# Linear-recurrence mixing, top-two mixture-of-experts GELU layer, and row normalisation

A Trainium2 kernel in raw Bass, and a series of changes to it. Each change is traced through the code, then its result is given.

The first phase takes the input in chunks of 256 rows through a scan, an output projection, a residual add, a normalisation and the router logits, with `skewed` issuing each engine's stages at fixed lags. VectorE then turns the routing into slot indices and an `expert` entry for each of `NJ` tiles of 256 slots, while ScalarE and VectorE split the expert weights into fp16 high and low parts. In the tile phase GpSimd gathers rows, TensorE transposes and multiplies, ScalarE applies GELU and scales the result, VectorE copies and splits operands, and GpSimd scatter-adds into `xs_rows`. A last pass loads `xs_rows`, normalises each row and stores `out`. Each engine runs its own queue, and the named semaphores carry every order between queues and DMAs.

## The inputs

The reference program's inputs, by name, type and shape:

~~~text
L0_attn_x: float32 [8, 512, 256]
L0_attn_a: float32 [256]
L0_attn_b: float32 [256]
L0_attn_w_out: float32 [256, 256]
L0_attn_b_out: float32 [256]
L0_ffn_router_w: float32 [8, 256]
L0_ffn_w1: float32 [8, 256, 1024]
L0_ffn_w2: float32 [8, 1024, 256]
~~~

## The kernel

This version passes the check below. Parts that the changes do not touch are left out, as marked.

~~~python
from contextlib import ExitStack
import concourse.bass as bass
from concourse import mybir
F32 = mybir.dt.float32
F16 = mybir.dt.float16
BF16 = mybir.dt.bfloat16
I32 = mybir.dt.int32
U32 = mybir.dt.uint32
ALU = mybir.AluOpType
ACT = mybir.ActivationFunctionType
AX = mybir.AxisListType
P = 128
EPS = 1e-5
XS = 2048.0
S_TOP = 16384.0
def later(c, ring=2):
    return not isinstance(c, int) or c >= ring
def skewed(eng, n, stages, first=0, unroll=2):
    looped = [s for s in stages if s[0] is not None]
    deepest = max(lag for lag, _ in looped)
    lo = max(deepest + 2, first)
    lo += -lo % unroll
    hi = n - (n - lo) % unroll
    def straight(steps):
        for s in steps:
            for lag, stage in stages:
                if lag is None:
                    if s < first:
                        stage(s)
                elif 0 <= s - lag < n:
                    stage(s - lag, (s - lag) % unroll, (s - lag) // unroll)
    straight(range(lo))
    with eng.Fori(lo // unroll, hi // unroll) as i:
        for v in range(unroll):
            for lag, stage in looped:
                stage(i * unroll + (v - lag), (v - lag) % unroll, i + (v - lag) // unroll)
    straight(range(hi, n + deepest))
def build(nc, x, a, b, w_out, b_out, router_w, w1, w2, out, xh_rows, xs_rows, w_rows):
    B, S, D = x.shape
    E, _, H = w1.shape
    N = B * S
    NT = N // P
    DC = D // P
    HC = H // P
    K = 2
    CT = 2
    CH = CT * P
    NCH = N // CH
    RING = 4
    SUB = 2
    SL = SUB * P
    NJ = (K * N - E) // SL + E
    NQ = NJ * SUB
    FT = 4
    NF = NT // FT
    NH = NT // 2 * K
    WE = DC * H
    assert S == 2 * CH == FT * P and WE == HC * D == RING * CT * D and DC == 2 and NT * E <= 512
    x_c = x.rearrange("b (h k p) d -> (b h) p k d", h=2, p=P)
    out_f = out.rearrange("b (k p) d -> b p k d", p=P)
    xh_c = xh_rows.rearrange("(c k p) n -> c p k n", k=CT, p=P)
    xs_c = xs_rows[0:N, :].rearrange("(c k p) n -> c p k n", k=CT, p=P)
    xs_f = xs_rows[0:N, :].rearrange("(c k p) n -> c p k n", k=FT, p=P)
    w_c = [w1.rearrange("e (c p) h -> e p c h", p=P), w2.rearrange("e (c p) n -> e p c n", p=P)]
    with ExitStack() as ctx:
        def sb(name, shape, dt):
            return ctx.enter_context(nc.sbuf_tensor(name, shape, dt))
        def sem(name):
            return ctx.enter_context(nc.semaphore(name))
        def pair(name, n=2):
            return [sem(f"{name}{u}") for u in range(n)]
        bank = [ctx.enter_context(nc.psum_tensor(f"bank{i}", [P, 512], F32)) for i in range(8)]
        wbuf = [sb(f"wbuf{m}", [P, E + 1, WE], F32) for m in range(2)]
# ... lines 74 to 76 left out
        def w16(m, e, off, n):
            return wpart[m][:, bass.ds(e * (2 * WE) + off, n)]
        ident = sb("ident", [P, P], F32)
        ident16 = sb("ident16", [P, P], F16)
# ... lines 81 to 85 left out
        code = sb("code", [P, 2, NH], F16)
        iota_j = sb("iota_j", [P, NJ, E], F32)
        dump = sb("dump", [P, NQ], F32)
        one_e = sb("one_e", [P, E], F32)
        ab = sb("ab", [P, 2, DC], F32)
# ... lines 91 to 100 left out
        def part(shape, dt=F32):
            words = 1
            for d in shape:
                words *= d
            words = words * (1 if dt == F32 else 0.5)
            v = arena[:, int(taken[0]):int(taken[0] + words)]
            taken[0] += words
            assert taken[0] <= 9216
            v = v if dt == F32 else v.bitcast(dt)
            names = "abcd"[:len(shape)]
            return v.rearrange(f"p ({' '.join(names)}) -> p {' '.join(names)}", **dict(zip(names, shape)))
        def parts(shape, dt=F32):
            return [part(shape, dt) for _ in range(2)]
        def ring(name, shape, dt):
            return [sb(f"{name}{u}", shape, dt) for u in range(2)]
        xin, xpb, xs = ([v[:, r] for r in range(RING)] for v in rows[:3])
        xhl = [rows[3][:, r].rearrange("p k d -> p (k d)").bitcast(F16).rearrange("p (k d) -> p k d", k=CT)
# ... lines 118 to 135 left out
        uny = sb("uny", [P, 1], F32)
        def rt(name, shape=(P, NT, E), dt=F32):
            return sb(name, list(shape), dt)
        ex, pr = rt("ex"), rt("pr")
        eq, oh1, oh2 = rt("eq"), rt("oh1"), rt("oh2")
        mx, sm, rs = rt("mx", (P, NT)), rt("sm", (P, NT)), rt("rs", (P, NT))
        p1, p2, k1 = rt("p1", (P, NT)), rt("p2", (P, NT)), rt("k1", (P, NT))
        wab = rt("wab", (P, K, NT))
        both = rt("both", (P, E, NT), F16)
        ptot, incl, slot = rt("ptot", (P, E, NT)), rt("incl", (P, E, NT)), rt("slot", (P, E, NT))
        cnt, nt, endt, base = rt("cnt", (P, E)), rt("nt", (P, E)), rt("endt", (P, E)), rt("base", (P, E))
        sl = rt("sl", (P, K, NT))
        sli, slr_i, slj_i = (rt(n, (P, K, NT), I32) for n in ("sli", "slr_i", "slj_i"))
        slr, slj = rt("slr", (P, NT * K), F16), rt("slj", (P, NT * K), F16)
        past = rt("past", (1, NJ, E))
        expf = rt("expf", (1, NJ))
        expert = rt("expert", (1, NJ + 1), I32)
        v0, vs, va, vneg, vk = (rt(n, (P, NQ)) for n in ("v0", "vs", "va", "vneg", "vk"))
        tok = rt("tok", (P, NQ))
        idx = rt("idx", (P, 3, NQ), U32)
        wabT = rt("wabT", (K * NT, P))
        taken[0] = 0
        row1h = parts([P, NH], F16)
        iota_r = part([P, NH], F16)
        col1h = parts([NQ, NH], F16)
        taken[0] = 0
        xg = parts([SUB, 2 * D], F16)
        xgT = parts([2 * DC, SL], F16)
        g = part([4, 512])
        hh = parts([HC, SL], F16)
        hl = parts([HC, SL], F16)
# ... lines 167 to 204 left out
        w1_loaded = sem("w1_loaded")
        w2_loaded = pair("w2_loaded")
        sq_done = sem("sq_done")
        sqa_done = sem("sqa_done")
# ... lines 209 to 219 left out
        place_done = sem("place_done")
        route_ready = sem("route_ready")
        ix_ready = sem("ix_ready")
        iw_ready = sem("iw_ready")
# ... lines 224 to 228 left out
        w_stored = sem("w_stored")
        dump_ready = sem("dump_ready")
        xg_loaded = pair("xg_loaded")
        xgT_done = sem("xgT_done")
        xgT_ready = sem("xgT_ready")
        up_done = sem("up_done")
        gelu_done = sem("gelu_done")
        hh_done = sem("hh_done")
        h_ready = sem("h_ready")
        down_done = sem("down_done")
        ys_ready = sem("ys_ready")
        y_added = sem("y_added")
        f_loaded = pair("f_loaded")
        f_stat = sem("f_stat")
        f_mv = sem("f_mv")
        f_std = sem("f_std")
        f_rstd = sem("f_rstd")
        f_shift = sem("f_shift")
        f_out = sem("f_out")
        f_stored = pair("f_stored")
        def apart(eng, semaphore, value):
            eng.wait_ge(semaphore, value)
            eng.sem_inc(passed, 1)
        passed = sem("passed")
        block = ctx.enter_context(nc.Block())
        @block.sync
        def _(sp):
            def load_x(c, u, quarter):
                if later(c, RING):
                    sp.wait_ge(xT_done, c - 3)
                    apart(sp, xpb_done, c - 3)
                sp.dma_start(xin[u], x_c[bass.ds(c, 1)].rearrange("a p k d -> (a p) k d")
                             ).then_inc(x_loaded[u], 16)
            def load_matrix(m, e, loaded):
                place = wbuf[m][:, bass.ds(e + 1, 1), :].rearrange("p a (c n) -> p (a c) n", c=w_c[m].shape[2])
                sp.dma_start(place, w_c[m][bass.ds(e, 1)].rearrange("a p c n -> (a p) c n")
                             ).then_inc(loaded, 16)
            def load_w1(c, u, quarter):
                if u % 2 == 0:
                    e = quarter * 2 + u // 2
                    if later(e, 1):
                        apart(sp, w1_loaded, 16 * e)
                    load_matrix(0, e, w1_loaded)
            def load_w2(e):
                if e >= 2:
                    sp.wait_ge(w2_loaded[e % 2], 16 * (e // 2))
                load_matrix(1, e, w2_loaded[e % 2])
            skewed(sp, NCH, [(0, load_x), (4, load_w1)], unroll=RING)
            for e in range(E // 2):
                load_w2(e)
            sp.wait_ge(xT_done, NCH)
            sp.wait_ge(xpb_done, NCH)
            load_w2(4)
            sp.wait_ge(add_done, NCH)
            load_w2(5)
            sp.wait_ge(t2_done, NCH)
            sp.wait_ge(lo_done, NCH)
            for r in range(RING):
                sp.wait_ge(xs_stored[r], 16 * (NCH // RING))
            load_w2(6)
            for r in range(RING):
                sp.wait_ge(xh_stored[r], 16 * (NCH // RING))
            load_w2(7)
            sp.wait_ge(wabT_ready, 1)
            sp.dma_start(w_rows.rearrange("(n p) o -> n (p o)", p=P), wabT[:, :]).then_inc(w_stored, 16)
            def load_f(c, u, half):
                if later(c):
                    apart(sp, f_loaded[u], 16 * half)
                sp.dma_start(rf[:, bass.ds(c * FT, FT), :], xs_f[bass.ds(c, 1)].rearrange("a p k n -> (a p) k n")
                             ).then_inc(f_loaded[u], 16)
            def store_f(c, u, half):
                apart(sp, f_out, c + 1)
                if later(c):
                    apart(sp, f_stored[u], 16 * half)
                sp.dma_start(out_f[bass.ds(c, 1)].rearrange("a p k d -> (a p) k d"),
                             of[:, bass.ds(c * FT, FT), :]).then_inc(f_stored[u], 16)
            sp.wait_ge(y_added, 16 * NQ)
            skewed(sp, NF, [(0, load_f)])
            skewed(sp, NF, [(0, store_f)])
            for u in range(2):
                sp.wait_ge(f_stored[u], 16 * (NF // 2))
        @block.gpsimd
        def _(pool):
            made = [0]
            def fill(ins):
                made[0] += 1
                ins.then_inc(iota_made, 1)
                pool.wait_ge(iota_made, made[0])
            nc.gpsimd.memset(ones_ch, 1.0)
            nc.gpsimd.memset(eps1[:, :], EPS / XS ** 2)
# ... lines 319 to 328 left out
            nc.gpsimd.iota(tile_k[:, :, :], pattern=[[0, E], [SL, NT // 2]], base=0, channel_multiplier=0, **loose)
            nc.gpsimd.iota(iota_j[:, :, :], pattern=[[1, NJ], [0, E]], base=0, channel_multiplier=0, **loose)
            nc.gpsimd.iota(dump[:, :], pattern=[[0, NJ], [P, SUB]], base=N, channel_multiplier=1, **loose)
            nc.gpsimd.iota(code[:, 0, :], pattern=[[P, NT // 2], [0, K]], base=1, channel_multiplier=1, **loose)
            nc.gpsimd.iota(code[:, 1, :], pattern=[[-P, NT // 2], [0, K]], base=-1, channel_multiplier=-1, **loose)
# ... lines 334 to 336 left out
            def residual(c, u, quarter):
                pool.wait_ge(x_loaded[u], 16 * (quarter + 1))
                if later(c, RING):
                    pool.wait_ge(add_done, c - 3)
                nc.gpsimd.tensor_tensor(xpb[u], xin[u], bout, ALU.add).then_inc(xpb_done, 1)
            def low_part(c, u, quarter):
                pool.wait_ge(hi_done, c + 1)
                nc.gpsimd.tensor_tensor(xhl[u][:, :, D:2 * D], xs[u], xhl[u][:, :, 0:D], ALU.subtract
                                        ).then_inc(lo_done, 1)
            pool.wait_ge(small_loaded, 16 * 6)
            skewed(pool, NCH, [(0, residual), (4, low_part)], unroll=RING)
            loose = dict(allow_small_or_imprecise_dtypes=True)
            nc.gpsimd.iota(iota_r, pattern=[[1, P], [0, NH]], base=0, channel_multiplier=0, **loose
                           ).then_inc(consts_made, 1)
            pool.wait_ge(sqa_done, 1)
            nc.gpsimd.partition_all_reduce(sqa[:, :], sqm[:, :], P, bass.bass_isa.ReduceOp.max
                                           ).then_inc(sqa_done, 1)
            def column(idxs, kind, j, copied):
                nc.gpsimd.tensor_copy(idxs[:, :], idx[:, kind, bass.ds(j * SUB, SUB)]).then_inc(copied, 1)
                apart(pool, copied, j + 1)
            def gather(j, u, half):
                if later(j):
                    apart(pool, xg_loaded[u], 32 * half)
                column(ix[u], 0, j, ix_ready)
                if later(j):
                    apart(pool, xgT_done, j - 1)
                for q in range(SUB):
                    nc.gpsimd.indirect_dma_start(
                        out=xg[u][:, q, :], out_offset=None, in_=xh_rows,
                        in_offset=bass.IndirectOffsetOnAxis(ap=ix[u][:, q:q + 1], axis=0)
                        ).then_inc(xg_loaded[u], 16)
            def gather_w(j, u, half):
                if isinstance(j, int) and j == 0:
                    pool.wait_ge(w_stored, 16)
                if later(j):
                    apart(pool, wsl_loaded[u], 32 * half)
                column(iw[u], 1, j, iw_ready)
                if later(j):
                    apart(pool, ys_ready, SUB * (j - 1))
                for q in range(SUB):
                    nc.gpsimd.indirect_dma_start(
                        out=wsl[u][:, q:q + 1], out_offset=None, in_=w_rows,
                        in_offset=bass.IndirectOffsetOnAxis(ap=iw[u][:, q:q + 1], axis=0)
                        ).then_inc(wsl_loaded[u], 16)
            def scatter(j, u, half):
                if not isinstance(j, int) or j >= 1:
                    apart(pool, y_added, 32 * j)
                column(iy[u], 2, j, iy_ready)
                apart(pool, ys_ready, SUB * (j + 1))
                for q in range(SUB):
                    nc.gpsimd.indirect_dma_start(
                        out=xs_rows, out_offset=bass.IndirectOffsetOnAxis(ap=iy[u][:, q:q + 1], axis=0),
                        in_=ys[u][:, q, :], in_offset=None, compute_op=ALU.add).then_inc(y_added, 16)
            for r in range(RING):
                pool.wait_ge(xh_stored[r], 16 * (NCH // RING))
                pool.wait_ge(xs_stored[r], 16 * (NCH // RING))
            pool.wait_ge(route_ready, 1)
            pool.wait_ge(dump_ready, 16)
            skewed(pool, NJ, [(0, gather), (3, scatter), (1, gather_w)])
        @block.tensor
        def _(pe):
            def transpose_x(c, u, quarter):
                pe.wait_ge(x_loaded[u], 16 * (quarter + 1))
                if later(c):
                    pe.wait_ge(bx_done, c - 1)
                for dc in range(DC):
                    for k in range(CT):
                        last = pe.transpose(bank[u % 2][:, dc * CH + k * P:dc * CH + (k + 1) * P],
                                            xin[u][:, k, dc * P:(dc + 1) * P], ident[:, :])
                last.then_inc(xT_done, 1)
            def project(c, r, quarter):
                u = r % 2
                pe.wait_ge(scan_done, c + 1)
                if later(c):
                    pe.wait_ge(add_done, c - 1)
                for k in range(CT):
                    for dc in range(DC):
                        last = pe.matmul(bank[2 + u][:, k * D:(k + 1) * D], y[u][:, dc, k * P:(k + 1) * P],
                                         woT[:, dc, :], start=(dc == 0), stop=(dc == DC - 1))
                last.then_inc(proj_done, 1)
            def transpose_xs(c, u, quarter):
                pe.wait_ge(norm_done, c + 1)
                if later(c):
                    pe.wait_ge(xsT_done, c - 1)
                for dc in range(DC):
                    for k in range(CT):
                        last = pe.transpose(bank[4 + u % 2][:, dc * CH + k * P:dc * CH + (k + 1) * P],
                                            xs[u][:, k, dc * P:(dc + 1) * P], ident[:, :])
                last.then_inc(t2_done, 1)
            def logits(c, r, quarter):
                u = r % 2
                pe.wait_ge(xsT_done, c + 1)
                for k in range(CT):
                    for dc in range(DC):
                        last = pe.matmul(bank[6][:, bass.ds((c * CT + k) * E, E)],
                                         xsT[u][:, dc * CH + k * P:dc * CH + (k + 1) * P],
                                         rwT[:, dc, :], start=(dc == 0), stop=(dc == DC - 1))
                last.then_inc(logit_done, 1)
# ... lines 435 to 459 left out
            def transpose_g(j, u, half):
                pe.wait_ge(xg_loaded[u], 32 * (half + 1))
                if later(j):
                    pe.wait_ge(xgT_ready, j - 1)
                t16 = bank[4 + u][:, :].bitcast(F16)
                for q in range(2 * DC):
                    for k in range(SUB):
                        last = pe.transpose(t16[:, q * SL + k * P:q * SL + (k + 1) * P],
                                            xg[u][:, k, q * P:(q + 1) * P], ident16[:, :])
                last.then_inc(xgT_done, 1)
            def up(j, u, half):
                e = pe.value_load(expert[0:1, bass.ds(j, 1)], min_val=0, max_val=E - 1)
                pe.wait_ge(w_ready, e * 2 + 2)
                if not isinstance(j, int) or j >= 1:
                    pe.wait_ge(gelu_done, 4 * j)
                pe.wait_ge(xgT_ready, j + 1)
                for hc in range(HC):
# ... lines 477 to 484 left out
                    if hc % 2 == 1:
                        last.then_inc(up_done, 1)
            def down(j, u, half):
                e = pe.value_load(expert[0:1, bass.ds(j, 1)], min_val=0, max_val=E - 1)
                if not isinstance(j, int) or j >= 1:
                    pe.wait_ge(ys_ready, SUB * j)
                for hc in range(HC):
                    if hc % 2 == 0:
                        pe.wait_ge(h_ready, 4 * j + hc // 2 + 1)
                    w_hi = w16(1, e, hc * D, D)
                    w_lo = w16(1, e, WE + hc * D, D)
                    for q in range(SUB):
                        c = slice(q * P, (q + 1) * P)
                        o = bank[6 + q][:, 0:D]
                        pe.matmul(o, hh[u][:, hc, c], w_hi, start=(hc == 0), stop=False)
                        pe.matmul(o, hh[u][:, hc, c], w_lo, start=False, stop=False)
                        last = pe.matmul(o, hl[u][:, hc, c], w_hi, start=False, stop=(hc == HC - 1))
                last.then_inc(down_done, 1)
            pe.wait_ge(route_ready, 1)
            skewed(pe, NJ, [(0, transpose_g), (1, up), (2, down)])
        @block.scalar
        def _(act):
            def square(m, e, loaded, count):
                act.wait_ge(loaded, 16 * count)
                act.wait_ge(sq_done, m * E + e)
                act.activation(junk[:, :], wbuf[m][:, bass.ds(e + 1, 1), :].rearrange("p a n -> p (a n)"),
                               ACT.Square, accum_out=sq[:, m, bass.ds(e, 1)]).then_inc(sq_done, 1)
            def square_w1(c, u, quarter):
                if u % 2 == 0:
                    e = quarter * 2 + u // 2
                    square(0, e, w1_loaded, e + 1)
            def scale_b(c, r, quarter):
                u = r % 2
                act.wait_ge(xT_done, c + 1)
                if later(c):
                    act.wait_ge(scan_done, c - 1)
                for dc in range(DC):
                    last = act.activation(bx[u][:, dc, :], bank[u][:, dc * CH:(dc + 1) * CH], ACT.Copy,
                                          scale=ab[:, 1, dc:dc + 1])
                last.then_inc(bx_done, 1)
            def deviation(c, r, quarter):
                u = r % 2
                act.wait_ge(mv_done, c + 1)
                if later(c):
                    act.wait_ge(rstd_done, c - 1)
                act.activation(std[u][:, :], mv[u][:, :, 1], ACT.Sqrt, bias=eps1[:, 0:1], scale=XS ** -2
                               ).then_inc(std_done, 1)
            def high_part(c, u, quarter):
                act.wait_ge(norm_done, c + 1)
                if later(c, RING):
                    act.wait_ge(xh_stored[u], 16 * quarter)
                act.activation(xhl[u][:, :, 0:D], xs[u], ACT.Copy).then_inc(hi_done, 1)
            def store_x(c, u, quarter):
                act.wait_ge(norm_done, c + 1)
                act.dma_start(xs_c[bass.ds(c, 1)].rearrange("a p k n -> (a p) k n"), xs[u]
                              ).then_inc(xs_stored[u], 16)
                act.wait_ge(hi_done, c + 1)
                act.wait_ge(lo_done, c + 1)
                act.dma_start(xh_c[bass.ds(c, 1)].rearrange("a p k n -> (a p) k n"), xhl[u]
                              ).then_inc(xh_stored[u], 16)
            def copy_xsT(c, r, quarter):
                u = r % 2
                act.wait_ge(t2_done, c + 1)
                if later(c):
                    act.wait_ge(logit_done, c - 1)
                act.activation(xsT[u], bank[4 + u][:, :], ACT.Copy).then_inc(xsT_done, 1)
            with nc.allow_non_contiguous_dma(reason="two vectors, one element a partition"):
                act.dma_start(ab[:, 0, :], a.rearrange("(c p) -> p c", p=P)).then_inc(small_loaded, 16)
                act.dma_start(ab[:, 1, :], b.rearrange("(c p) -> p c", p=P)).then_inc(small_loaded, 16)
            act.dma_start(wo, w_out.rearrange("(c p) d -> p c d", p=P)).then_inc(small_loaded, 16)
            act.dma_start(rw, router_w).then_inc(small_loaded, 16)
            for k in range(CT):
                act.dma_start(bout[:, k, :], b_out.partition_broadcast(P)).then_inc(small_loaded, 16)
            act.wait_ge(small_loaded, 16 * 6)
            act.dma_start(xs_rows[N:N + SL, :].rearrange("(k p) n -> p k n", p=P), bout).then_inc(dump_ready, 16)
            act.activation(th[:, :], ab[:, 0, :], ACT.Tanh).then_inc(th_ready, 1)
            act.wait_ge(param_T, 1)
            act.activation(rwT[:, :, :].rearrange("p c e -> p (c e)"), bank[6][:, 0:DC * E], ACT.Copy)
            act.activation(woT[:, :, :].rearrange("p c e -> p (c e)"), bank[7][:, :], ACT.Copy
                           ).then_inc(param_ready, 1)
            act.wait_ge(consts_made, 1)
            skewed(act, NCH, [(3, deviation), (0, scale_b), (4, high_part), (4, copy_xsT), (5, store_x), (5, square_w1)], unroll=RING)
            square(1, 0, w2_loaded[0], 1)
            act.wait_ge(ex_in, 1)
            act.activation(ex[:, :, :], ex[:, :, :], ACT.Exp, scale=1.0 / XS).then_inc(ex_out, 1)
            for e in range(1, E):
                square(1, e, w2_loaded[e % 2], e // 2 + 1)
            act.wait_ge(sqa_done, 2)
            act.activation(top[:, :], sqa[:, :], ACT.Sqrt).then_inc(top_done, 1)
            act.wait_ge(scales_ready, 1)
            act.wait_ge(dump_ready, 16)
            def split_high(e):
                for m in range(2):
                    if e:
                        act.wait_ge(w_ready, 2 * (e - 1) + m + 1)
                    act.activation(w16(m, e, 0, WE), wbuf[m][:, e + 1, :], ACT.Copy, scale=ws[:, m:m + 1]
                                   ).then_inc(whi_done, 1)
            split_high(0)
            def gelu(j, u, half):
                for q in range(4):
                    act.wait_ge(up_done, 4 * j + q + 1)
                    if not isinstance(j, int) or j >= 1:
                        act.wait_ge(h_ready, 4 * (j - 1) + q + 1)
                    act.activation(g[:, q, :], bank[q][:, :], ACT.Gelu, scale=unz[:, 0:1]
                                   ).then_inc(gelu_done, 1)
            def copy_y(j, u, half):
                act.wait_ge(down_done, j + 1)
                act.wait_ge(wsl_loaded[u], 32 * (half + 1))
                if later(j):
                    act.wait_ge(y_added, 32 * (j - 1))
                for q in range(SUB):
                    act.activation(ys[u][:, q, :], bank[6 + q][:, 0:D], ACT.Copy, scale=wsl[u][:, q:q + 1]
                                   ).then_inc(ys_ready, 1)
            split_high(1)
            skewed(act, NJ, [(0, gelu), (None, lambda s: split_high(s + 2)), (1, copy_y)], first=E - 2)
            def f_deviation(c, u, half):
                act.wait_ge(f_mv, c + 1)
                if later(c):
                    act.wait_ge(f_rstd, c - 1)
                act.activation(fstd[u][:, :], fmv[u][:, :, 1], ACT.Sqrt, bias=eps2[:, 0:1]).then_inc(f_std, 1)
            def f_apply(c, u, half):
                apart(act, f_shift, c + 1)
                for k in range(FT):
                    last = act.activation(of[:, bass.ds(c * FT + k, 1), :].rearrange("p t d -> p (t d)"),
                                          rf[:, bass.ds(c * FT + k, 1), :].rearrange("p t d -> p (t d)"),
                                          ACT.Identity, bias=fshift[u][:, k:k + 1], scale=frstd[u][:, k:k + 1])
                last.then_inc(f_out, 1)
            skewed(act, NF, [(0, f_deviation), (1, f_apply)])
        @block.vector
        def _(dve):
            def scan(c, r, quarter):
                u = r % 2
                dve.wait_ge(bx_done, c + 1)
                if later(c):
                    dve.wait_ge(proj_done, c - 1)
                if u == 1:
                    dve.wait_ge(scan_done, c)
                for dc in range(DC):
                    last = dve.tensor_tensor_scan(
                        out=y[u][:, dc, :], data0=decay[:, dc, :], data1=bx[u][:, dc, :],
                        initial=0.0 if u == 0 else y[0][:, dc, CH - 1:CH], op0=ALU.mult, op1=ALU.add)
                last.then_inc(scan_done, 1)
            def add(c, r, quarter):
                u = r % 2
                dve.wait_ge(proj_done, c + 1)
                dve.wait_ge(xpb_done, c + 1)
                dve.tensor_tensor(res[u][:, :, :].rearrange("p k d -> p (k d)"), bank[2 + u][:, :],
                                  xpb[r][:, :, :].rearrange("p k d -> p (k d)"), ALU.add).then_inc(add_done, 1)
            def statistics(c, r, quarter):
                u = r % 2
                dve.wait_ge(add_done, c + 1)
                for k in range(CT):
                    last = dve.bn_stats(stats[u][:, k, :], res[u][:, k, :])
                last.then_inc(stat_done, 1)
                apart(dve, stat_done, c + 1)
                for k in range(CT):
                    last = dve.bn_aggr(mv[u][:, k, :], stats[u][:, k, :])
                last.then_inc(mv_done, 1)
# ... lines 643 to 663 left out
            def link(ins):
                step[0] += 1
                ins.then_inc(dve_step, 1)
                dve.wait_ge(dve_step, step[0])
            def over_e(v):
                return v[:, :].unsqueeze(2).to_broadcast([P, NT, E])
            def over_t(v):
                return v[:, :].unsqueeze(2).to_broadcast([P, E, NT])
            def te(v):
                return v[:, :, :].rearrange("p e t -> p t e")
# ... lines 674 to 719 left out
            link(dve.tensor_copy(sli[:, :, :], sl[:, :, :]))
            dve.tensor_scalar(slr_i[:, :, :], sli[:, :, :], P - 1, None, ALU.bitwise_and)
            link(dve.tensor_scalar(slj_i[:, :, :], sli[:, :, :], 7, None, ALU.logical_shift_right))
            tk = "p (t k) -> p k t"
            dve.tensor_copy(slr[:, :].rearrange(tk, k=K), slr_i[:, :, :])
            link(dve.tensor_copy(slj[:, :].rearrange(tk, k=K), slj_i[:, :, :]))
            dve.wait_ge(consts_made, 3)
            for h in range(2):
                def over(v, n):
                    return v.unsqueeze(1).to_broadcast([P, n, NH])
                link(dve.tensor_tensor(col1h[h], iota_r[:, 0:NQ, :], over(slj[:, h * NH:(h + 1) * NH], NQ),
                                       ALU.is_equal))
                dve.tensor_tensor(col1h[h], col1h[h], over(code[:, h, :], NQ), ALU.mult)
                dve.tensor_tensor(row1h[h], iota_r, over(slr[:, h * NH:(h + 1) * NH], P), ALU.is_equal
                                  ).then_inc(onehot_ready, 1)
                if h == 0:
                    dve.wait_ge(sq_done, 2 * E)
                    dve.tensor_reduce(sqm[:, :], sq[:, :, :], AX.X, ALU.max).then_inc(sqa_done, 1)
            dve.wait_ge(top_done, 1)
            link(dve.tensor_scalar(top[:, :], top[:, :], 2.0 ** -40, None, ALU.max))
            link(dve.tensor_scalar(pow2[:, :].bitcast(I32), top[:, :].bitcast(I32), 0x7F800000, None,
                                   ALU.bitwise_and))
            link(dve.reciprocal(ipow2[:, :], pow2[:, :]))
            link(dve.tensor_scalar(ws[:, :], ipow2[:, :], S_TOP, None, ALU.mult))
            dve.tensor_scalar(unz[:, :], pow2[:, 0:1], 1.0 / (S_TOP * XS), None, ALU.mult)
            link(dve.tensor_scalar(hs[:, :], ipow2[:, 0:1], S_TOP / 256, None, ALU.mult))
            dve.scalar_tensor_tensor(out=uny[:, :], in0=pow2[:, 0:1], scalar=256 * XS / S_TOP ** 2,
                                     in1=pow2[:, 1:2], op0=ALU.mult, op1=ALU.mult).then_inc(scales_ready, 1)
            link(dve.tensor_tensor(sm[:, :], p1[:, :], p2[:, :], ALU.add))
            link(dve.reciprocal(rs[:, :], sm[:, :]))
            link(dve.tensor_scalar(rs[:, :], rs[:, :], uny[:, 0:1], None, ALU.mult))
            dve.tensor_tensor(wab[:, 0, :], p1[:, :], rs[:, :], ALU.mult)
            dve.tensor_tensor(wab[:, 1, :], p2[:, :], rs[:, :], ALU.mult).then_inc(wab_ready, 1)
            link(dve.tensor_tensor(past[:, :, :], iota_j[0:1, :, :],
                                   endt[0:1, :].unsqueeze(1).to_broadcast([1, NJ, E]), ALU.is_ge))
            link(dve.tensor_reduce(expf[:, :], past[:, :, :], AX.X, ALU.add))
            dve.tensor_scalar(expert[:, 0:NJ], expf[:, :], float(E - 1), None, ALU.min)
            dve.wait_ge(wabT_done, 1)
            dve.tensor_copy(wabT[:, :], bank[2][0:K * NT, 0:P]).then_inc(wabT_ready, 1)
            def split_low(e):
                for m in range(2):
                    dve.wait_ge(whi_done, 2 * e + m + 1)
                    dve.scalar_tensor_tensor(out=w16(m, e, WE, WE), in0=wbuf[m][:, e + 1, :],
                                             scalar=ws[:, m:m + 1], in1=w16(m, e, 0, WE),
                                             op0=ALU.mult, op1=ALU.subtract).then_inc(w_ready, 1)
            dve.wait_ge(onehot_used, 1)
            link(dve.tensor_copy(v0[:, :], bank[0][:, 0:NQ]))
            dve.tensor_scalar(vk[:, :], bank[1][:, 0:NQ], 0.0, float(N), ALU.not_equal, ALU.mult)
            link(dve.tensor_tensor(vs[:, :], bank[1][:, 0:NQ], v0[:, :], ALU.add))
            dve.tensor_scalar(vneg[:, :], vs[:, :], 0.0, float(N // 2), ALU.is_lt, ALU.mult)
            dve.scalar_tensor_tensor(out=v0[:, :], in0=vs[:, :], scalar=0.0, in1=dump[:, :],
                                     op0=ALU.is_equal, op1=ALU.mult)
            link(dve.scalar_tensor_tensor(out=va[:, :], in0=vs[:, :], scalar=-1.0, in1=vs[:, :],
                                          op0=ALU.mult, op1=ALU.max))
            link(dve.tensor_tensor(va[:, :], va[:, :], vneg[:, :], ALU.add))
            link(dve.tensor_scalar(tok[:, :], va[:, :], -1.0, 0.0, ALU.add, ALU.max))
            dve.tensor_copy(idx[:, 0, :], tok[:, :])
            dve.tensor_tensor(idx[:, 1, :], tok[:, :], vk[:, :], ALU.add)
            dve.tensor_tensor(idx[:, 2, :], tok[:, :], v0[:, :], ALU.add).then_inc(route_ready, 1)
            split_low(0)
            def columns(j, u, half):
                dve.wait_ge(xgT_done, j + 1)
                if later(j):
                    dve.wait_ge(up_done, 4 * (j - 1))
                dve.tensor_copy(xgT[u].rearrange("p q s -> p (q s)"), bank[4 + u][:, :].bitcast(F16)
                                ).then_inc(xgT_ready, 1)
            def split(j, u, half):
                if later(j):
                    dve.wait_ge(down_done, j - 1)
                for q in range(4):
                    hi = hh[u][:, 2 * q:2 * q + 2, :].rearrange("p c s -> p (c s)")
                    lo = hl[u][:, 2 * q:2 * q + 2, :].rearrange("p c s -> p (c s)")
                    dve.wait_ge(gelu_done, 4 * j + q + 1)
                    dve.tensor_scalar(hi, g[:, q, :], hs[:, 0:1], None, ALU.mult).then_inc(hh_done, 1)
                    dve.wait_ge(hh_done, 4 * j + q + 1)
                    dve.scalar_tensor_tensor(out=lo, in0=g[:, q, :], scalar=hs[:, 0:1], in1=hi,
                                             op0=ALU.mult, op1=ALU.subtract).then_inc(h_ready, 1)
            skewed(dve, NJ, [(0, columns), (1, split), (None, lambda s: split_low(s + 1))], first=E - 1)
            def f_statistics(c, u, half):
                apart(dve, f_loaded[u], 16 * (half + 1))
                if later(c):
                    apart(dve, f_std, c - 1)
                for k in range(FT):
                    last = dve.bn_stats(fstats[u][:, k, :],
                                        rf[:, bass.ds(c * FT + k, 1), :].rearrange("p t d -> p (t d)"))
                last.then_inc(f_stat, 1)
                apart(dve, f_stat, c + 1)
                for k in range(FT):
                    last = dve.bn_aggr(fmv[u][:, k, :], fstats[u][:, k, :])
                last.then_inc(f_mv, 1)
            def f_scale(c, u, half):
                dve.wait_ge(f_std, c + 1)
                if later(c):
                    dve.wait_ge(f_out, c - 1)
                dve.reciprocal(frstd[u][:, :], fstd[u][:, :]).then_inc(f_rstd, 1)
                dve.wait_ge(f_rstd, c + 1)
                dve.scalar_tensor_tensor(out=fshift[u][:, :], in0=fmv[u][:, :, 0], scalar=-1.0,
                                         in1=frstd[u][:, :], op0=ALU.mult, op1=ALU.mult).then_inc(f_shift, 1)
            skewed(dve, NF, [(0, f_statistics), (1, f_scale)])
_INS = ["L0_attn_x", "L0_attn_a", "L0_attn_b", "L0_attn_w_out", "L0_attn_b_out", "L0_ffn_router_w", "L0_ffn_w1",
        "L0_ffn_w2"]
def kernel(**inputs):
# ... lines 822 to 826 left out
    for name in _INS:
        v = np.ascontiguousarray(inputs[name])
        arrays[name] = v
        args.append(nc.dram_tensor(name, v.shape, mybir.dt.from_np(v.dtype), kind="ExternalInput").ap())
    B, S, D = inputs["L0_attn_x"].shape
    args.append(nc.dram_tensor("out", (B, S, D), F32, kind="ExternalOutput").ap())
    args.append(nc.dram_tensor("xh_rows", (B * S, 2 * D), F16, kind="Internal").ap())
    args.append(nc.dram_tensor("xs_rows", (B * S + 256, D), F32, kind="Internal").ap())
    args.append(nc.dram_tensor("w_rows", (2 * B * S, 1), F32, kind="Internal").ap())
    build(nc, *args)
    r = run_bass_kernel_spmd(nc, [arrays], core_ids=[0])
    return r.results[0]["out"]
~~~

## The check

Each version is built for the chip and then run in the instruction-level simulator with its race detector on. The run must end, and the outputs must be finite and agree with the reference within bounds. A version can fail by a data race (a PSUM bank conflict among them), a semaphore race, a deadlock, NaN or inf, wrong values, a read of memory that it has not written, or a refusal by the build. The simulator fills memory that was never written with NaN and refuses most reads of bytes that still belong to an earlier tile.

## Change 1, to the kernel above

~~~diff
--- before.py
+++ after.py
@@ -15,7 +15,7 @@
 S_TOP = 16384.0
 def later(c, ring=2):
     return not isinstance(c, int) or c >= ring
-def skewed(eng, n, stages, first=0, unroll=2):
+def skewed(eng, n, stages, first=0, last=0, there=None, unroll=2):
     looped = [s for s in stages if s[0] is not None]
     deepest = max(lag for lag, _ in looped)
     lo = max(deepest + 2, first)
@@ -51,6 +51,7 @@
     SL = SUB * P
     NJ = (K * N - E) // SL + E
     NQ = NJ * SUB
+    LAST = 5
     FT = 4
     NF = NT // FT
     NH = NT // 2 * K
@@ -151,6 +152,7 @@
         expf = rt("expf", (1, NJ))
         expert = rt("expert", (1, NJ + 1), I32)
         v0, vs, va, vneg, vk = (rt(n, (P, NQ)) for n in ("v0", "vs", "va", "vneg", "vk"))
+        used = rt("used", (1, 1), I32)
         tok = rt("tok", (P, NQ))
         idx = rt("idx", (P, 3, NQ), U32)
         wabT = rt("wabT", (K * NT, P))
@@ -238,6 +240,7 @@
         down_done = sem("down_done")
         ys_ready = sem("ys_ready")
         y_added = sem("y_added")
+        all_added = sem("all_added")
         f_loaded = pair("f_loaded")
         f_stat = sem("f_stat")
         f_mv = sem("f_mv")
@@ -249,6 +252,8 @@
         def apart(eng, semaphore, value):
             eng.wait_ge(semaphore, value)
             eng.sem_inc(passed, 1)
+        def tiles_used(eng):
+            return eng.value_load(used[0:1, 0:1], min_val=1, max_val=NJ)
         passed = sem("passed")
         block = ctx.enter_context(nc.Block())
         @block.sync
@@ -302,7 +307,7 @@
                     apart(sp, f_stored[u], 16 * half)
                 sp.dma_start(out_f[bass.ds(c, 1)].rearrange("a p k d -> (a p) k d"),
                              of[:, bass.ds(c * FT, FT), :]).then_inc(f_stored[u], 16)
-            sp.wait_ge(y_added, 16 * NQ)
+            sp.wait_ge(all_added, 1)
             skewed(sp, NF, [(0, load_f)])
             skewed(sp, NF, [(0, store_f)])
             for u in range(2):
@@ -392,7 +397,10 @@
                 pool.wait_ge(xs_stored[r], 16 * (NCH // RING))
             pool.wait_ge(route_ready, 1)
             pool.wait_ge(dump_ready, 16)
-            skewed(pool, NJ, [(0, gather), (3, scatter), (1, gather_w)])
+            tiles = tiles_used(pool)
+            skewed(pool, NJ, [(0, gather), (3, scatter), (1, gather_w)], last=LAST, there=tiles)
+            pool.wait_ge(y_added, tiles * 32)
+            pool.sem_inc(all_added, 1)
         @block.tensor
         def _(pe):
             def transpose_x(c, u, quarter):
@@ -501,7 +509,7 @@
                         last = pe.matmul(o, hl[u][:, hc, c], w_hi, start=False, stop=(hc == HC - 1))
                 last.then_inc(down_done, 1)
             pe.wait_ge(route_ready, 1)
-            skewed(pe, NJ, [(0, transpose_g), (1, up), (2, down)])
+            skewed(pe, NJ, [(0, transpose_g), (1, up), (2, down)], last=LAST, there=tiles_used(pe))
         @block.scalar
         def _(act):
             def square(m, e, loaded, count):
@@ -564,10 +572,9 @@
                            ).then_inc(param_ready, 1)
             act.wait_ge(consts_made, 1)
             skewed(act, NCH, [(3, deviation), (0, scale_b), (4, high_part), (4, copy_xsT), (5, store_x), (5, square_w1)], unroll=RING)
-            square(1, 0, w2_loaded[0], 1)
             act.wait_ge(ex_in, 1)
             act.activation(ex[:, :, :], ex[:, :, :], ACT.Exp, scale=1.0 / XS).then_inc(ex_out, 1)
-            for e in range(1, E):
+            for e in range(E):
                 square(1, e, w2_loaded[e % 2], e // 2 + 1)
             act.wait_ge(sqa_done, 2)
             act.activation(top[:, :], sqa[:, :], ACT.Sqrt).then_inc(top_done, 1)
@@ -596,7 +603,9 @@
                     act.activation(ys[u][:, q, :], bank[6 + q][:, 0:D], ACT.Copy, scale=wsl[u][:, q:q + 1]
                                    ).then_inc(ys_ready, 1)
             split_high(1)
-            skewed(act, NJ, [(0, gelu), (None, lambda s: split_high(s + 2)), (1, copy_y)], first=E - 2)
+            act.wait_ge(route_ready, 1)
+            skewed(act, NJ, [(0, gelu), (None, lambda s: split_high(s + 2)), (1, copy_y)], first=E - 2,
+                   last=LAST, there=tiles_used(act))
             def f_deviation(c, u, half):
                 act.wait_ge(f_mv, c + 1)
                 if later(c):
@@ -753,6 +762,7 @@
             link(dve.tensor_tensor(past[:, :, :], iota_j[0:1, :, :],
                                    endt[0:1, :].unsqueeze(1).to_broadcast([1, NJ, E]), ALU.is_ge))
             link(dve.tensor_reduce(expf[:, :], past[:, :, :], AX.X, ALU.add))
+            dve.tensor_scalar(used[:, :], endt[0:1, E - 1:E], float(NJ - LAST), None, ALU.max)
             dve.tensor_scalar(expert[:, 0:NJ], expf[:, :], float(E - 1), None, ALU.min)
             dve.wait_ge(wabT_done, 1)
             dve.tensor_copy(wabT[:, :], bank[2][0:K * NT, 0:P]).then_inc(wabT_ready, 1)
@@ -794,7 +804,8 @@
                     dve.wait_ge(hh_done, 4 * j + q + 1)
                     dve.scalar_tensor_tensor(out=lo, in0=g[:, q, :], scalar=hs[:, 0:1], in1=hi,
                                              op0=ALU.mult, op1=ALU.subtract).then_inc(h_ready, 1)
-            skewed(dve, NJ, [(0, columns), (1, split), (None, lambda s: split_low(s + 1))], first=E - 1)
+            skewed(dve, NJ, [(0, columns), (1, split), (None, lambda s: split_low(s + 1))], first=E - 1,
+                   last=LAST, there=tiles_used(dve))
             def f_statistics(c, u, half):
                 apart(dve, f_loaded[u], 16 * (half + 1))
                 if later(c):
~~~

The change adds a tile count `used`, has the GpSimd queue signal `all_added` once `y_added` reaches `tiles * 32`, makes `sp` wait on that, and gives `skewed` parameters its body does not read. Two things are to be checked: whether `y_added` at `tiles * 32` covers every scatter issued before `load_f` reads `xs_rows`, and whether `used` is written before each engine's `tiles_used` loads it.

Each `scatter(j)` issues two DMAs that add 16 each to `y_added`, and for j ≥ 1 the queue first passes `apart(pool, y_added, 32 * j)`. All `NJ` tiles run, so at `pool.wait_ge(y_added, tiles * 32)` tiles 0 to NJ-2 have landed. If `used` is `NJ`, the wait demands 32·NJ, the last tile included. If it is smaller, the last tile lies past `endt[0:1, E - 1:E]` and its slots are empty: `vs` and `tok` are 0, `v0` is `dump`, and the scatters add to rows N to N+255. `load_f` reads `xs_rows[0:N, :]`, so every scatter it depends on has landed.

VectorE writes `used` before the `idx[:, 2, :]` operation that raises `route_ready`, and the Trainium skill's PSUM page calls that queue strict FIFO. GpSimd, TensorE and ScalarE wait on `route_ready` before loading; VectorE loads after several `link` waits. The moved `square` of expert 0 keeps its arguments and its place in the `sq_done` order. ScalarE's new wait closes no circle: `split_high(1)` already waited on `w_ready`, raised by `split_low(0)`, which is issued behind that `idx` write.

Verdict: it passes the check.

Result: the version passed the check.

## Change 2, on top of change 1

~~~diff
--- before.py
+++ after.py
@@ -20,14 +20,18 @@
     deepest = max(lag for lag, _ in looped)
     lo = max(deepest + 2, first)
     lo += -lo % unroll
-    hi = n - (n - lo) % unroll
+    hi = n - last
+    hi -= (hi - lo) % unroll
     def straight(steps):
         for s in steps:
             for lag, stage in stages:
                 if lag is None:
                     if s < first:
                         stage(s)
-                elif 0 <= s - lag < n:
+                elif n - last <= s - lag < n:
+                    with eng.If(there > s - lag):
+                        stage(s - lag, (s - lag) % unroll, (s - lag) // unroll)
+                elif 0 <= s - lag < n - last:
                     stage(s - lag, (s - lag) % unroll, (s - lag) // unroll)
     straight(range(lo))
     with eng.Fori(lo // unroll, hi // unroll) as i:
~~~

The change makes `skewed` end its loop by `n - last` and put each stage of the last `last` tiles under `eng.If(there > s - lag)`. Two things are to be checked: whether every wait in a tile that runs is met by increments from tiles that also run on the other engines, and whether the loop and both `straight` calls issue each stage of tiles below `n - last` exactly once.

The four tile queues pass `last=LAST` and a `there` loaded from the same word `used`, so a guarded tile runs on all four or on none, and the tiles that run are 0 to used-1. Apart from `w_ready` and `w_stored`, which no guarded stage raises, every wait of tile j counts work of tiles up to j: `transpose_g` needs `xg_loaded[u]` at `32 * (half + 1)`, `up` needs `gelu_done` at `4 * j`, `gelu` needs `up_done` at `4 * j + q + 1`, and `scatter` needs `ys_ready` at `SUB * (j + 1)`. All of these come from tiles that run, and the remaining stages keep their queue order. `y_added` ends at exactly `tiles * 32`. Since `used` is at least the last expert's end, a skipped tile holds no token.

`lo` is 6 for GpSimd, 4 for TensorE, 6 for ScalarE and 8 for VectorE. For a given lag the first `straight` ends at tile lo-1-lag, the loop covers lo-lag to hi-1-lag, and the second `straight` covers hi-lag to n-1. As `hi` is at most n-5, no looped tile needs a guard. With `last=0` the guarded range is empty and `there` is never compared.

Verdict: it passes the check.

Result: the version passed the check.

## Change 3, on top of change 2

~~~diff
--- before.py
+++ after.py
@@ -513,7 +513,7 @@
                         last = pe.matmul(o, hl[u][:, hc, c], w_hi, start=False, stop=(hc == HC - 1))
                 last.then_inc(down_done, 1)
             pe.wait_ge(route_ready, 1)
-            skewed(pe, NJ, [(0, transpose_g), (1, up), (2, down)], last=LAST, there=tiles_used(pe))
+            skewed(pe, NJ, [(0, transpose_g), (1, up), (2, down)])
         @block.scalar
         def _(act):
             def square(m, e, loaded, count):
~~~

The change drops `last` and `there` from the tensor engine's `skewed` call, so `transpose_g`, `up` and `down` are issued for all `NJ` tiles while the other engines keep their guards. Two things are to be checked: whether `expert` holds a valid index for every tile up to `NJ`, and whether each wait on `xg_loaded`, `xgT_ready`, `gelu_done` and `h_ready` is met for tiles at or past `used`.

`dve.tensor_scalar(expert[:, 0:NJ], expf[:, :], float(E - 1), None, ALU.min)` writes all `NJ` entries. At or past the last expert's end `expf` is 8 and the entry is 7, inside `max_val=E - 1`; the unguarded `split_low` calls raise `w_ready` to the 16 that `up` then needs. The index is valid.

K·N is a multiple of 256, so `NJ` is K·N/256 + 7, and `used` equals `NJ` only if the eight experts leave 1792 slots empty, 224 each on average. Half-empty last tiles give NJ-3. Let U be such a `used`. GpSimd skips `gather(U)`, so `xg_loaded[U % 2]` stays at 32·(U//2), while `transpose_g(U)` waits for 32 more.

On the TensorE queue that wait stands before `up(U-1)`, so `up_done` stays at 4(U-1). ScalarE's `gelu(U-1)` needs 4(U-1)+1 and stands before `copy_y(U-2)`, so `ys_ready` stays at 2(U-2). GpSimd's `scatter(U-2)` needs 2(U-1), and every gather behind it is guarded off. TensorE waits on GpSimd, GpSimd on ScalarE, ScalarE on TensorE.

Verdict: it deadlocks.

Result: the version deadlocked.

~~~text
DeadlockException: Deadlock detected!
simulate(): machine quiescent with 13 timeline(s) still parked — deadlock:
  Core 0: PL waits for ACT, ACT waits for PE, PE waits for PL.
  The program has branches, so an instruction said to be still to come may never run.
  Core 0: PL is stuck at I-903 (EventSemaphore, just before kernel.py:396): ys_ready (Sem172) is 68 and must be >= 70. ACT I-5136 (Activation, kernel.py:607) would add 1, but comes 11 instructions after I-5118, where ACT is stuck; 9 more instructions would add to it.
  Core 0: ACT is stuck at I-5118 (EventSemaphore, just before kernel.py:599): up_done (Sem167) is 140 and must be >= 141. PE I-2719 (Matmult, kernel.py:496) adds 1 on each pass of its loop, and P
~~~
